# A change to a kernel

A Trainium2 kernel in Tile. Each change is traced through the code before it is run; then its result is given, and at the end why.

## The inputs

From the reference program:

~~~python
kernel_name = 'mk_adaln_d1_jaxref_r4_a8c630'
_drawn_inputs = setup_inputs
def setup_inputs(seed: int=0):
    np.random.seed(seed)
    _w = jnp.asarray
    def _L0_attn_setup():
        import jax, jax.numpy as jnp
        import numpy as np
        B, S, DIM = (2, 512, 256)
        H, DH = (16, 64)
        WIN = 128
        key = jax.random.key(seed)
        k1, k2, k3 = jax.random.split(key, 3)
        x = jax.random.normal(k1, (B, S, DIM), dtype=jnp.float32)
        Wqkv = jax.random.normal(k2, (DIM, 3 * H * DH), dtype=jnp.float32) * DIM ** (-0.5)
        Wout = jax.random.normal(k3, (H * DH, DIM), dtype=jnp.float32) * (H * DH) ** (-0.5)
        return {'x': x, 'Wqkv': Wqkv, 'Wout': Wout}
    _L0_attn_in = _L0_attn_setup()
    def _L0_ffn_setup():
        import math
        import jax, jax.numpy as jnp
        import numpy as np
        B, L, D, FF, E, K = (4, 512, 256, 1024, 8, 2)
        CAPACITY_FACTOR = 1.25
        T = B * L
        CAP = math.ceil(CAPACITY_FACTOR * T * K / E)
        key = jax.random.key(seed)
        ks = jax.random.split(key, 7)
        return {'h': jax.random.normal(ks[0], (B, L, D), dtype=jnp.float32), 'gate_w': 0.02 * jax.random.normal(ks[1], (E, D), dtype=jnp.float32), 'gate_b': jnp.zeros((E,), dtype=jnp.float32), 'W1': 0.02 * jax.random.normal(ks[2], (E, D, FF), dtype=jnp.float32), 'b1': jnp.zeros((E, FF), dtype=jnp.float32), 'W2': 0.02 * jax.random.normal(ks[3], (E, FF, D), dtype=jnp.float32), 'b2': jnp.zeros((E, D), dtype=jnp.float32)}
    _L0_ffn_in = _L0_ffn_setup()
    _L0_c = _w((lambda *s: np.random.randn(*s).astype(np.float32) * 0.05)(2, 256))
    _L0_wmod = _w((lambda *s: np.random.randn(*s).astype(np.float32) * 0.05)(256, 6 * 256) * 256 ** (-0.5))
    _d = {'L0_attn_x': _L0_attn_in['x'], 'L0_attn_Wqkv': _L0_attn_in['Wqkv'], 'L0_attn_Wout': _L0_attn_in['Wout'], 'L0_ffn_gate_w': _L0_ffn_in['gate_w'], 'L0_ffn_gate_b': _L0_ffn_in['gate_b'], 'L0_ffn_W1': _L0_ffn_in['W1'], 'L0_ffn_b1': _L0_ffn_in['b1'], 'L0_ffn_W2': _L0_ffn_in['W2'], 'L0_ffn_b2': _L0_ffn_in['b2'], 'L0_c': _L0_c, 'L0_wmod': _L0_wmod}
    _x0 = _d['L0_attn_x']
    _d['L0_attn_x'] = jax.random.normal(jax.random.fold_in(jax.random.key(seed), 1), (2, 2048, 256), dtype=_x0.dtype)
    del _x0
    return _d
def setup_inputs(seed=0):
    import zlib
    import numpy as np
    out = dict(_drawn_inputs(seed))
    spreads = {'L0_ffn_gate_b': (0.0, 0.8), 'L0_ffn_b1': (0.0, 0.8), 'L0_ffn_b2': (0.0, 0.8)}
    factors = {'L0_ffn_gate_w': 5.811, 'L0_ffn_W1': 7.522, 'L0_ffn_W2': 6.024}
    for name, (base, spread) in spreads.items():
        noise = np.random.default_rng([zlib.crc32(name.encode()), seed]).standard_normal(out[name].shape)
        drawn = base * np.exp(spread * noise) if base else spread * noise
        out[name] = jnp.asarray(drawn.astype(out[name].dtype))
    for name, factor in factors.items():
        out[name] = (out[name] * factor).astype(out[name].dtype)
    return out
~~~

## The kernel

This version passes the check below. Parts that the changes do not touch are left out, as marked.

~~~python
from contextlib import ExitStack
import concourse.bass as bass
import concourse.tile as tile
from concourse import mybir
from concourse._compat import with_exitstack
from concourse.masks import make_identity
FP = mybir.dt.float32
FR = mybir.dt.float32r
I32 = mybir.dt.int32
AF = mybir.ActivationFunctionType
ALU = mybir.AluOpType
AX = mybir.AxisListType
PSUM = bass.MemoryType.PSUM
DRAM = bass.MemoryType.DRAM
P = 128
EPS = 1e-5
MASKED = -1e30
LOG_TINY = -87.33654
BIG = 3.0e38
@with_exitstack
def adaln_block_kernel(
    ctx: ExitStack,
# ... lines 23 to 35 left out
):
    nc = tc.nc
    B, S, D = x.shape
    DH = 64
    H = wqkv.shape[1] // 3 // DH
    HD = H * DH
    E, _, FF = w1.shape
    CAP = 640
    KC = 2
    BUF = KC * CAP
    NSLOT = E * BUF
    T = B * S
    NT = T // P
    ND = D // P
    NP = H // 2
    NF = FF // P
    NB = BUF // P
    SBT = 2
    NG = NT // SBT
    GPB = S // P // SBT
    TS = SBT * P
    EARLY = 4 * P
    WIDE = 6
    QSCALE = DH ** -0.5
    ROW = D + 2 + B * E
    TOK = D
    WGT = D + 2
    xf = x.rearrange("b s d -> (b s) d")
    of = out.rearrange("b s d -> (b s) d")
    dram = ctx.enter_context(tc.tile_pool(name="dram", bufs=1, space=DRAM))
    xbuf = dram.tile([NSLOT, ROW], FP, name="xbuf", tag="xbuf")
    const = ctx.enter_context(tc.tile_pool(name="const", bufs=1))
    bigw = ctx.enter_context(tc.tile_pool(name="bigw", bufs=1))
    stage = ctx.enter_context(tc.tile_pool(name="stage", bufs=2))
    ring = {}
    def bank(name, shape=(P, 512)):
        return ring["pool"].tile(list(shape), FP, tag="ring", name=name, bufs=ring["bufs"])
    ident = const.tile([P, P], FP, name="ident")
    gbr = const.tile([P, B, D], FP, name="gbr")
    rowd = dram.tile([B, 4, D], FP, name="rowd", tag="rowd")
    b1T = const.tile([P, E * NF], FP, name="b1T")
    tri = const.tile([P, P], FP, name="tri")
    ones = const.tile([P, P], FP, name="ones")
    gwT = const.tile([P, ND, E], FP, name="gwT")
    gbias = const.tile([P, E], FP, name="gbias")
    rev = const.tile([P, E], FP, name="rev")
    pref = const.tile([P, NT + 1, KC, E], FP, name="pref")
    tokid = const.tile([P, NT], I32, name="tokid")
    shift = const.tile([P, 2], FP, name="shift")
    fill = const.tile([P, E], I32, name="fill")
    eps = const.tile([P, SBT], FP, name="eps")
    mhalf = const.tile([P, SBT], FP, name="mhalf")
    xp = ctx.enter_context(tc.tile_pool(name="xp", bufs=3))
    cl = ctx.enter_context(tc.tile_pool(name="close", bufs=2))
    small = ctx.enter_context(tc.tile_pool(name="small", bufs=3))
    rows = {}
    def load_rows(b):
        rows["at"] = cl.tile([P, 3, D], FP, tag="rows", name=f"rows_{b}", bufs=1)
        nc.sync.dma_start(
            out=rows["at"].rearrange("p i d -> p (i d)"),
            in_=rowd[b : b + 1, 0:3, :].rearrange("a i d -> a (i d)").to_broadcast([P, 3 * D]),
        )
    def split(hi, lo, raw, scale=None, eng=nc.vector, keep=False):
        if scale is None:
            parts = [nc.scalar.copy(hi, raw), eng.tensor_tensor(lo, raw, hi, ALU.subtract)]
            for p in parts if keep else ():
                tc.keep_in_program_order(p)
        else:
            nc.scalar.mul(hi, raw, scale)
            nc.vector.scalar_tensor_tensor(lo, raw, scale, hi, ALU.mult, ALU.subtract)
    def load(src, shape, name, pool=stage):
        raw = pool.tile(shape, FP, tag="raw", name=f"raw_{name}", bufs=2)
        nc.sync.dma_start(out=raw, in_=src)
        return raw
    def load_split(hi, lo, src, shape, name, scale=None, pool=stage, eng=nc.vector):
        split(hi, lo, load(src, shape, name, pool), scale, eng)
    class Expert:
        def __init__(self, e):
            self.e, self.w, self.raws, self.pieces = e, None, {}, self.steps()
        def parts(self):
            if self.w is None:
                tag = ("big", "odd")[self.e % 2]
                self.w = bigw.tile(
                    [P, 2, ND * FF + NF * D], FR, tag=tag, name=f"we_{self.e}", bufs=1
                )
            return (
                self.w[:, :, 0 : ND * FF].rearrange("p a (k f) -> p a k f", k=ND),
                self.w[:, :, ND * FF :].rearrange("p a (k d) -> p a k d", k=NF),
            )
        def get(self, i):
            e, s = self.e, slice(i % 2 * FF // 2, (i % 2 + 1) * FF // 2)
            if i < 2:
                src, shape = w1[e, :, s].rearrange("(k p) f -> p k f", p=P), [P, ND, FF // 2]
            else:
                src, shape = w2[e, s, :].rearrange("(k p) d -> p k d", p=P), [P, NF // 2, D]
            self.raws[i] = load(src, shape, f"w_{e}_{i}")
        def use(self, i):
            wa, wb = self.parts()
            if i < 2:
                s = slice(i * FF // 2, (i + 1) * FF // 2)
                hi, lo = wa[:, 0, :, s], wa[:, 1, :, s]
            else:
                s = slice((i - 2) * NF // 2, (i - 1) * NF // 2)
                hi, lo = wb[:, 0, s, :], wb[:, 1, s, :]
            split(hi, lo, self.raws.pop(i), keep=self.e > 1)
        def steps(self):
            ahead = 2 if self.e < 2 else 0
            for i in range(ahead):
                self.get(i)
            if ahead:
                yield
            for i in range(4):
                if not ahead:
                    self.get(i)
                self.use(i)
                if ahead and i + ahead < 4:
                    self.get(i + ahead)
                yield
    attn = ExitStack()
    aw = attn.enter_context(tc.tile_pool(name="attn_w", bufs=1))
    wq = bigw.tile([P, 2, ND, 3 * HD], FR, tag="big", name="wq")
    wo = aw.tile([P, 2, NP, D], FR, name="wo")
    after = aw.tile([P, P], FP, name="after")
    within = aw.tile([P, P], I32, name="within")
    kr = bigw.tile([P, 2, NP, 2 * SBT, P], FR, tag="odd", name="kr")
    cols = aw.tile([P, 2, ND, B], FP, name="cols")
    def load_x(g):
        xg = xp.tile([P, SBT, D], FP, tag="x", name=f"x_{g}")
        nc.sync.dma_start(
            out=xg, in_=xf[g * TS : (g + 1) * TS, :].rearrange("(t p) d -> p t d", p=P)
        )
        return xg
    wk = attn.enter_context(tc.tile_pool(name="work", bufs=2, reuse_waits="tile"))
    psa = attn.enter_context(tc.tile_pool(name="psa", bufs=2, space=PSUM, reuse_waits="tile"))
    ring.update(pool=psa, bufs=6)
    def norm_stats(src, name):
        mv = small.tile([P, SBT, 2], FP, tag="mv", name=f"mv_{name}")
        for t in range(SBT):
            st = small.tile([P, 6], FP, tag="st", name=f"st_{name}_{t}")
            nc.vector.bn_stats(st, src[:, t, :])
            nc.vector.bn_aggr(mv[:, t, :], st)
        ve = small.tile([P, SBT], FP, tag="ve", name=f"ve_{name}")
        nc.gpsimd.tensor_tensor(ve, mv[:, :, 1], eps, ALU.add)
        rs = small.tile([P, SBT], FP, tag="rs", name=f"rs_{name}")
        nc.gpsimd.tensor_tensor(rs, ve, mhalf, ALU.pow)
        return mv, rs
    def passes(out_, pairs, start=True, stop=True, **kw):
        last = len(pairs) - 1
        for n, ((ah, al), (bh, bl)) in enumerate(pairs):
            for i, (a, b) in enumerate(((ah, bh), (ah, bl), (al, bh))):
                nc.tensor.matmul(
                    out=out_, lhsT=a, rhs=b,
                    start=start and n == 0 and i == 0,
                    stop=stop and n == last and i == 2, **kw,
                )
    qs, vs, xs, hs = {}, {}, {}, {}
    def norm(g):
        b = g // GPB
        xg = xs[g]
        mv, rs = norm_stats(xg, f"a{g}")
        yield
        z = wk.tile([P, SBT, D], FP, tag="t2", name=f"z_{g}")
        for t in range(SBT):
            nc.vector.tensor_scalar(
                z[:, t, :], xg[:, t, :], mv[:, t, 0:1], rs[:, t : t + 1],
                ALU.subtract, ALU.mult,
            )
        yield
        tp = bank(f"tp_h{g}")
        for k in range(ND):
            for t in range(SBT):
                nc.tensor.transpose(
                    tp[:, k * TS + t * P : k * TS + (t + 1) * P], z[:, t, k * P : (k + 1) * P], ident
                )
        hT = wk.tile([P, ND, TS], FP, tag="t2", name=f"hT_{g}")
        for k in range(ND):
            nc.vector.tensor_scalar(
                hT[:, k, :], tp[:, k * TS : (k + 1) * TS],
                cols[:, 1, k, b : b + 1], cols[:, 0, k, b : b + 1], ALU.mult, ALU.add,
            )
        yield
        hh = wk.tile([P, ND, TS], FR, tag="hh", name=f"hh_{g}")
        hl = wk.tile([P, ND, TS], FR, tag="hl", name=f"hl_{g}")
        nc.scalar.copy(hh, hT)
        yield
        nc.vector.tensor_tensor(hl, hT, hh, ALU.subtract)
        hs[g] = (hh, hl)
        yield
    def project_qk(g, p2, i):
        hh, hl = hs[g]
        slot = (g % 2) * SBT
        pq = bank(f"pq_{g}_{p2}_{i}")
        for j in range(2):
            f = slice(i * HD + (2 * p2 + j) * P, i * HD + (2 * p2 + j + 1) * P)
            passes(
                pq[:, j * TS : (j + 1) * TS],
                [
                    ((wq[:, 0, k, f], wq[:, 1, k, f]), (hh[:, k, :], hl[:, k, :]))
                    for k in range(ND)
                ],
            )
        if i == 0:
            qh = wk.tile([P, 2, TS], FR, tag="qh", name=f"qh_{g}_{p2}", bufs=3)
            ql = wk.tile([P, 2, TS], FR, tag="ql", name=f"ql_{g}_{p2}", bufs=3)
            qs[g, p2] = (qh, ql)
            src, dh, dl = pq.rearrange("p (j t) -> p j t", j=2), qh, ql
        else:
            src = pq.rearrange("p (j t n) -> p j t n", j=2, t=SBT)
            dh, dl = (kr[:, n, 2 * p2 : 2 * p2 + 2, slot : slot + SBT, :] for n in range(2))
        return dh, dl, src
    def part(dh, dl, src):
        nc.scalar.copy(dh, src)
        nc.vector.tensor_tensor(dl, src, dh, ALU.subtract)
    def project_v(g, t, hf):
        hh, hl = hs[g]
        pv = bank(f"pv_{g}_{t}_{hf}")
        f = slice(2 * HD + hf * 512, 2 * HD + (hf + 1) * 512)
        passes(
            pv,
            [
                (
                    (hh[:, k, t * P : (t + 1) * P], hl[:, k, t * P : (t + 1) * P]),
                    (wq[:, 0, k, f], wq[:, 1, k, f]),
                )
                for k in range(ND)
            ],
        )
        v = wl.tile([P, 512], FP, tag=f"v{t}{hf}", name=f"v_{g}_{t}_{hf}", bufs=1 + (t or hf))
        nc.scalar.copy(v, pv)
        vs[g, t, hf] = v
    first = norm(0)
    with tc.tile_pool(name="setup", bufs=1) as sp:
        cr = sp.tile([B * ND, P], FP, name="cr")
        nc.sync.dma_start(out=cr, in_=c.rearrange("b (k p) -> (b k) p", p=P))
        xs[0] = load_x(0)
        wm = sp.tile([P, ND, 6 * D], FP, name="wm")
        wmv = wmod.rearrange("(k p) f -> p k f", p=P)
        nc.sync.dma_start(out=wm[:, :, 0 : 2 * D], in_=wmv[:, :, 0 : 2 * D])
        gw = sp.tile([E, D], FP, name="gw")
        nc.scalar.dma_start(out=gw, in_=gate_w)
        b1r = sp.tile([E * NF, P], FP, name="b1r")
        nc.scalar.dma_start(out=b1r, in_=b1.rearrange("e (k p) -> (e k) p", p=P))
        nc.scalar.dma_start(
            out=gbias, in_=gate_b.rearrange("(a e) -> a e", a=1).to_broadcast([P, E])
        )
        make_identity(nc, ident)
        nc.gpsimd.memset(ones, 1.0)
        nc.gpsimd.affine_select(
            out=tri, in_=ones, pattern=[[1, P]], compare_op=ALU.is_gt, fill=0.0,
            base=0, channel_multiplier=-1,
        )
        zero = sp.tile([P, P], FP, name="zero")
        nc.gpsimd.memset(zero, 0.0)
        nc.gpsimd.affine_select(
            out=after, in_=zero, pattern=[[-1, P]],
            compare_op=ALU.is_ge, fill=MASKED, base=0, channel_multiplier=1,
        )
        wf = sp.tile([P, P], FP, name="wf")
        nc.gpsimd.affine_select(
            out=wf, in_=ones, pattern=[[1, P]], compare_op=ALU.is_gt, fill=0.0,
            base=0, channel_multiplier=-1,
        )
        nc.vector.tensor_copy(within, wf)
        irev = sp.tile([P, E], I32, name="irev")
        nc.gpsimd.iota(irev, pattern=[[-P, E]], base=E * P, channel_multiplier=0)
        nc.vector.tensor_copy(rev, irev)
        nc.gpsimd.iota(tokid, pattern=[[P, NT]], base=0, channel_multiplier=1)
        nc.vector.memset(pref[:, 0, :, :], 0.0)
        nc.vector.memset(eps, EPS)
        nc.vector.memset(mhalf, -0.5)
        next(first)
        sg = sp.tile([B * ND, P], FP, name="sg")
        nc.scalar.activation(sg, cr, AF.Exp, scale=-1.0)
        nc.vector.tensor_scalar(sg, sg, 1.0, None, ALU.add)
        nc.vector.reciprocal(sg, sg)
        nc.vector.tensor_tensor(sg, sg, cr, ALU.mult)
        tp = bank("tp_c")
        nc.tensor.transpose(tp[:, 0 : B * ND], sg, ident[0 : B * ND, 0 : B * ND])
        scT = sp.tile([P, B, ND], FP, name="scT")
        nc.vector.tensor_copy(scT.rearrange("p b k -> p (b k)"), tp[:, 0 : B * ND])
        mc = bank("mod_cols")
        for m in range(2):
            for d in range(ND):
                o = (m * ND + d) * B
                for k in range(ND):
                    nc.tensor.matmul(
                        out=mc[:, o : o + B],
                        lhsT=wm[:, k, m * D + d * P : m * D + (d + 1) * P],
                        rhs=scT[:, :, k],
                        start=(k == 0),
                        stop=(k == ND - 1),
                    )
        colf = cols.rearrange("p m d b -> p (m d b)")
        nc.vector.tensor_copy(colf[:, 0 : ND * B], mc[:, 0 : ND * B])
        nc.vector.tensor_scalar(
            colf[:, ND * B : 2 * ND * B], mc[:, ND * B : 2 * ND * B], 1.0, None, ALU.add
        )
        for _ in first:
            pass
        for i in range(2):
            for j in range(3):
                f = slice(j * HD + i * HD // 2, j * HD + (i + 1) * HD // 2)
                load_split(
                    wq[:, 0, :, f], wq[:, 1, :, f], wqkv[:, f].rearrange("(k p) f -> p k f", p=P),
                    [P, ND, HD // 2], f"wq{i}_{j}", QSCALE if j == 0 else None,
                    pool=sp if (3 * i + j) % 2 else stage,
                    eng=nc.gpsimd if j == 1 or (i, j) == (0, 2) else nc.vector,
                )
        nc.sync.dma_start(out=wm[:, :, 2 * D :], in_=wmv[:, :, 2 * D :])
        for i in range(2):
            s = slice(i * NP // 2, (i + 1) * NP // 2)
            load_split(
                wo[:, 0, s, :], wo[:, 1, s, :],
                wout[i * HD // 2 : (i + 1) * HD // 2, :].rearrange("(k p) d -> p k d", p=P),
                [P, NP // 2, D], f"wo{i}", pool=stage if i else sp,
                eng=nc.gpsimd if i else nc.vector,
            )
        part(*project_qk(0, 0, 0))
        tp = bank("tp_g")
        for k in range(ND):
            nc.tensor.transpose(
                tp[:, k * E : (k + 1) * E], gw[:, k * P : (k + 1) * P], ident[0:E, 0:E]
            )
        nc.vector.tensor_copy(gwT.rearrange("p k e -> p (k e)"), tp[:, 0 : ND * E])
        tp = bank("tp_b1")
        nc.tensor.transpose(tp[:, 0 : E * NF], b1r, ident[0 : E * NF, 0 : E * NF])
        nc.vector.tensor_copy(b1T, tp[:, 0 : E * NF])
        wide4 = sp.tile([B, 4, D], FP, name="wide4")
        sgn = sp.tile([B, D], FP, name="sgn")
        mag = sp.tile([B, D], FP, name="mag")
        for g in range(2):
            mr = bank(f"mod_rows{g}")
            for k in range(ND):
                nc.tensor.matmul(
                    out=mr[0:B, :],
                    lhsT=scT[:, :, k],
                    rhs=wm[:, k, (2 + 2 * g) * D : (4 + 2 * g) * D],
                    start=(k == 0),
                    stop=(k == ND - 1),
                )
            gate, plain = (mr[0:B, 0:D], mr[0:B, D:]) if g == 0 else (mr[0:B, D:], mr[0:B, 0:D])
            nc.vector.tensor_scalar(sgn, gate, 0.0, 2.0, ALU.is_ge, ALU.mult)
            nc.vector.tensor_scalar(sgn, sgn, -1.0, None, ALU.add)
            nc.vector.tensor_tensor(mag, gate, sgn, ALU.mult)
            nc.vector.scalar_tensor_tensor(
                wide4[:, 3 * g, :], mag, 0.25, sgn, ALU.max, ALU.mult
            )
            if g == 0:
                nc.vector.tensor_copy(wide4[:, 1, :], plain)
            else:
                nc.vector.tensor_scalar(wide4[:, 2, :], plain, 1.0, None, ALU.add)
        nc.sync.dma_start(out=rowd, in_=wide4)
        load_rows(0)
        for b in range(B):
            nc.sync.dma_start(out=gbr[:, b, :], in_=rowd[b, 3:4, :].to_broadcast([P, D]))
        xs[1] = load_x(1)
        blank = stage.tile([P, ROW], FP, tag="raw", name="blank")
        nc.gpsimd.memset(blank, 0.0)
        nc.gpsimd.memset(blank[:, TOK : TOK + 1].bitcast(I32), 2 * T)
    def clear(i):
        for r0 in range(i * BUF, (i + 1) * BUF, CAP):
            nc.scalar.dma_start(
                out=xbuf[r0 : r0 + CAP, :].rearrange("(p n) d -> p n d", p=P),
                in_=blank.rearrange("p (a d) -> p a d", a=1).to_broadcast([P, CAP // P, ROW]),
            )
    wl = attn.enter_context(tc.tile_pool(name="work_late", bufs=2, reuse_waits="tile"))
    early = attn.enter_context(tc.tile_pool(name="early", bufs=1, reuse_waits="tile"))
    def key_blocks(g, t):
        own = (g % 2) * SBT + t
        before = (own - 1) % (2 * SBT)
        if before < own:
            return slice(before, own + 1), 0
        return slice(own, before + 1, before - own), 1
    scs, pms, mxs, dens, pTs, avs = {}, {}, {}, {}, {}, {}
    def scores(g, hp):
        first = g % GPB == 0
        qh, ql = (a[:, hp % 2, :] for a in qs[g, hp // 2])
        sc = [bank(f"sc_{g}_{hp}_{h}", (P, SBT, 2 * P)) for h in range(2)]
        for t in range(SBT):
            blk, bef = key_blocks(g, t)
            lo = P if first and t == 0 else 0
            if lo:
                blk = slice(blk.start, blk.start + 1) if bef else slice(blk.stop - 1, blk.stop)
            for i in range(3):
                for h in range(2):
                    r = slice(h * DH, (h + 1) * DH)
                    q = (qh, qh, ql)[i]
                    nc.tensor.matmul(
                        out=sc[h][:, t, lo:],
                        lhsT=q[r, t * P : (t + 1) * P],
                        rhs=kr[r, (0, 1, 0)[i], hp, blk, :],
# ... lines 427 to 429 left out
    def pack(g, hp):
        sc = scs.pop((g, hp))
        pm = wk.tile([P, 2, SBT, P], FP, tag="pm", name=f"pm_{g}_{hp}", bufs=4)
        first = g % GPB == 0
        for h in range(2):
            blocks = sc[h].rearrange("p t (n k) -> p (t n) k", n=2)
            if first:
                nc.vector.tensor_tensor(pm[:, h, 0, :], blocks[:, 1, :], after, ALU.add)
                ts, own, before = slice(1, 2), slice(3, 4), slice(2, 3)
            elif key_blocks(g, 0)[1]:
                ts, own, before = slice(0, 2), slice(0, 4, 3), slice(1, 3)
            else:
                ts, own, before = slice(0, 2), slice(1, 4, 2), slice(0, 4, 2)
            n = ts.stop - ts.start
            nc.scalar.copy(pm[:, h, ts, :], blocks[:, own, :])
            nc.vector.copy_predicated(
                pm[:, h, ts, :],
# ... lines 447 to 450 left out
    def maximum(g, hp):
        mx = small.tile([P, 2, SBT], FP, tag="mx", name=f"mx_{g}_{hp}")
        nc.vector.tensor_reduce(
            mx.rearrange("p h t -> p (h t)"), pms[g, hp].rearrange("p h t k -> p (h t) k"), AX.X,
            ALU.max, negate=True,
        )
        mxs[g, hp] = mx
    def exps(g, hp, tiles):
        pm, mx = pms[g, hp], mxs[g, hp]
        if (g, hp) not in dens:
            dens[g, hp] = small.tile([P, 2, SBT], FP, tag="den", name=f"den_{g}_{hp}", bufs=4)
        den = dens[g, hp]
        for i in tiles:
            h, t = divmod(i, SBT)
            nc.scalar.activation(
                pm[:, h, t, :], pm[:, h, t, :], AF.Exp, bias=mx[:, h, t : t + 1],
                accum_out=den[:, h, t : t + 1],
            )
    def normalize(g, hp):
        pm, den = pms[g, hp], dens.pop((g, hp))
        rd = small.tile([P, 2, SBT], FP, tag="rd", name=f"rd_{g}_{hp}")
        nc.vector.reciprocal(rd, den)
        pmv = pm.rearrange("p h t k -> p (h t) k")
        nc.gpsimd.tensor_tensor(
            pmv, pmv,
            rd.rearrange("p h (t a) -> p (h t) a", a=1).to_broadcast([P, 2 * SBT, P]),
            ALU.mult,
        )
    tps = {}
    def turn(g, hp):
        pm = pms.pop((g, hp))
        tp = bank(f"tp_{g}_{hp}", (P, 2, SBT, P))
        for h in range(2):
            for t in range(SBT):
                nc.tensor.transpose(tp[:, h, t, :], pm[:, h, t, :], ident)
        tps[g, hp] = tp
    def unpack(g, hp):
        t0 = 1 if g % GPB == 0 else 0
        n = SBT - t0
        pT = wl.tile([P, 2, SBT, 2, P], FP, tag="pT", name=f"pT_{g}_{hp}")
# ... lines 491 to 501 left out
    def values(g, hp):
# ... lines 503 to 510 left out
        for n, (v, lo, hi, q0) in enumerate(parts):
# ... lines 512 to 518 left out
        ah = wl.tile([P, TS], FR, tag="ah", name=f"ah_{nm}")
        al = wl.tile([P, TS], FR, tag="al", name=f"al_{nm}")
# ... lines 521 to 524 left out
    def out_project(g, hp):
        ah, al = avs.pop((g, hp))
        if hp == 0:
            pos[g] = psa.tile([P, SBT, D], FP, tag="po", name=f"po_{g}")
        for t in range(SBT):
            s = slice(t * P, (t + 1) * P)
            passes(
                pos[g][:, t, :],
                [((ah[:, s], al[:, s]), (wo[:, 0, hp, :], wo[:, 1, hp, :]))],
                start=(hp == 0 and t == 0), stop=(hp == NP - 1), skip_group_check=True,
            )
    def close(g):
# ... lines 537 to 541 left out
        def wide2(a):
            return a.rearrange("p (t d) -> p t d", t=1).to_broadcast([P, SBT, D])
        h2 = cl.tile([P, SBT, ROW], FP, tag="h2", name=f"h2_{g}")
# ... lines 545 to 573 left out
        h2T = cl.tile([P, SBT * ND, P], FP, tag="h2T", name=f"h2T_{g}", bufs=1)
# ... lines 575 to 583 left out
        lg = small.tile([P, SBT, E], FP, tag="lg", name=f"lg_{g}")
# ... lines 585 to 588 left out
        def tile3(name):
            return small.tile([P, SBT, E], FP, tag=name, name=f"{name}_{g}", bufs=2)
        def tile2(name, n=SBT):
            return small.tile([P, n], FP, tag=name, name=f"{name}_{g}", bufs=2)
        def wide(a):
            return a.rearrange("p (t a) -> p t a", a=1).to_broadcast([P, SBT, E])
# ... lines 595 to 603 left out
        oh = small.tile([P, SBT, KC, E], FP, tag="oh", name=f"oh_{g}")
        pick = small.tile([P, SBT, KC], FP, tag="pick", name=f"pick_{g}")
# ... lines 606 to 611 left out
            first = tile2("first")
# ... lines 613 to 628 left out
        def totals(j, o):
            nc.tensor.matmul(
                out=cnt[:, o : o + KC * E], lhsT=ones,
                rhs=pref[:, j, :, :].rearrange("p k e -> p (k e)"), start=True, stop=True,
            )
            both = small.tile([P, KC, E], FP, tag="both", name=f"both_{g}_{o}", bufs=2)
            nc.vector.tensor_scalar(
                both.rearrange("p k e -> p (k e)"), cnt[:, o : o + KC * E], float(CAP), None, ALU.min
            )
            total = small.tile([P, E], FP, tag="total", name=f"total_{g}_{o}", bufs=2)
            nc.vector.tensor_tensor(total, both[:, 0, :], both[:, 1, :], ALU.add)
            return total
# ... lines 641 to 653 left out
        counts = small.tile([P, n], FP, tag="counts", name=f"counts_{g}", bufs=2)
# ... lines 655 to 666 left out
        def own(counts, name):
            mine = small.tile([P, SBT, KC, E], FP, tag="mine", name=f"{name}_mine_{g}", bufs=2)
            nc.vector.tensor_tensor(mine, counts, oh, ALU.mult)
            r = tile2(name, SBT * KC)
            nc.vector.tensor_reduce(r, mine.rearrange("p t k e -> p (t k) e"), AX.X, ALU.add)
            return r
        kept = small.tile([P, SBT, KC, E], FP, tag="kept", name=f"kept_{g}", bufs=2)
# ... lines 674 to 696 left out
        sslot = small.tile([P, SBT * KC], I32, tag="sslot", name=f"sslot_{g}")
# ... lines 698 to 717 left out
    LAG = 2
# ... lines 719 to 723 left out
    NI = len(items)
    xts, xTs, hms, yps, b2s = {}, {}, {}, {}, {}
    def narrow(q):
        return q > NI - NB // 2 + 1
    def load_b2(e):
        pool = mp if e else const
        b2s[e] = pool.tile([P, D], FP, tag="b2", name=f"b2_{e}")
        nc.sync.dma_start(out=b2s[e], in_=b2[e : e + 1, :].to_broadcast([P, D]))
    def load_slots(q, more=0):
        e, tiles = items[q]
        hi = items[q + more][1].stop
        m = hi - tiles.start
        if q < 2:
            xt = (cl if q else early).tile([P, m, ROW], FP, tag="xt", name=f"xt_{q}", bufs=1)
        else:
            w = WIDE if m > 4 or not more else 4
            xt = mp.tile([P, w, ROW], FP, tag=f"xt{w}", name=f"xt_{q}", bufs=1 if w == 4 else 2)
        r0 = (E - e) * BUF - hi * P
# ... lines 742 to 747 left out
    def turn_slots(q, n0):
        tiles = items[q][1]
        if n0 == 0:
# ... lines 751 to 753 left out
            xTs[q] = [
                (mp if q else early).tile([P, ND, w * P], FR, tag=f"xT{i}{w}", name=f"xT{i}_{q}")
# ... lines 756 to 771 left out
    def first_layer(q, f):
# ... lines 773 to 776 left out
        W = len(tiles) * P
        pool, w, bufs = (mp, WIDE * P, 1) if q else (early, W, 1)
        per = w // W
        if f % per == 0:
            first_layer.at = [
                pool.tile([P, w], FR, tag=f"hm{i}", name=f"hm{i}_{q}_{f}", bufs=2 + bufs)
# ... lines 783 to 786 left out
        r = pool.tile([P, w], FP, tag="r", name=f"r_{q}_{f}", bufs=1)
        nw = (W + 511) // 512
        for i in range(nw):
            s = slice(i * W // nw, (i + 1) * W // nw)
            if q:
                ph = pm_.tile([P, 512], FP, tag="ph", name=f"ph_{q}_{f}_{i}", bufs=3)
# ... lines 793 to 809 left out
    def second_layer(q, f, only=None):
# ... lines 811 to 814 left out
        if q not in yps:
            if q:
                yps[q] = [
                    pm_.tile([P, 2, D], FP, tag=f"y{i}", name=f"y{i}_{q}")
                    for i in range((len(tiles) + two - 1) // two)
                ]
            else:
                yps[q] = [psa.tile([P, 2, D], FP, tag="po", name="y0")]
        for n in range(len(tiles)):
            if only is not None and n != only:
                continue
            s = slice(n * P, (n + 1) * P)
            passes(
                yps[q][n // two][:, n % two, :],
                [((hh[:, s], hl[:, s]), (wb[:, 0, f, :], wb[:, 1, f, :]))],
                start=(f == 0 and n % two == 0), stop=(f == NF - 1), skip_group_check=True,
            )
    scales = {}
    def scale_of(q, n):
        o = WGT + items[q][0]
        pool = mp if q else early
        gw_ = pool.tile([P, D], FP, tag="gw", name=f"gw_{q}_{n}", bufs=6 if q else 1)
        wt = [xts[q][:, n, o + b * E : o + b * E + 1] for b in range(B)]
        scaled = nc.scalar.mul(gw_, gbr[:, 0, :], wt[0])
        if q not in (0, 1, 5):
            tc.keep_in_program_order(scaled)
        nc.vector.scalar_tensor_tensor(gw_, gbr[:, 1, :], wt[1], gw_, ALU.mult, ALU.add)
        tok = pool.tile([P, 1], I32, tag="tok", name=f"tok_{q}_{n}", bufs=7 if q else 1)
        nc.gpsimd.tensor_copy(tok, xts[q][:, n, TOK : TOK + 1].bitcast(I32))
        return gw_, tok
    given = {}
    ready = []
    def results(q, n0, m):
        e = items[q][0]
        two = 1 if narrow(q) else 2
        if q:
            ys = mp.tile([P, 2, D], FP, tag="ys", name=f"ys_{q}_{n0}", bufs=4)
        else:
            ys = early.tile([P, 2, D], FP, tag="ys", name=f"ys_{q}_{n0}")
        nc.vector.tensor_tensor(
            ys[:, 0:m, :], yps[q][n0 // two][:, 0:m, :],
            b2s[e].rearrange("p (a d) -> p a d", a=1).to_broadcast([P, m, D]), ALU.add,
        )
        ready.extend((q, n0 + i, ys[:, i, :]) for i in range(m))
    def give():
        for q, n, y in ready:
            gw_, tok = scales.pop((q, n)) if q else scale_of(q, n)
            (nc.vector if items[q][0] == E - 1 else nc.gpsimd).tensor_tensor(y, y, gw_, ALU.mult)
            add = nc.gpsimd.indirect_dma_start(
                out=of,
                out_offset=bass.IndirectOffsetOnAxis(
                    ap=tok[:, 0:1], axis=0
                ),
                in_=y,
                in_offset=None,
                bounds_check=T - 1,
                oob_is_err=False,
                compute_op=ALU.add,
            )
            ins = add.ins
            for other in given.get(q, ()):
                tc.declare_no_dep(ins, other, reason="different rows")
            given.setdefault(q, []).append(ins)
        ready.clear()
    NU = NG * NP
    NW = NU // 2
    VALUES = [[(0, 0)], [(1, 0)], [(0, 1)], [(1, 1)]]
    LAST_VALUES = [[(0, 0), (1, 0)], [(0, 1)], [], []]
    NORM = ["0B", "1A", "1H", "2A", "2B"]
    CLOSE = ["0H", "1A", "1B", "2H", "3H", "4A", "4B", "5H", "6A", "6B", "6C"]
    LATE = {
        NG - 3: ["0H", "1A", "1B", "2B", "2H", "3A", "3B", "3H", "3C", "3C", "3C"],
        NG - 2: ["0H", "1A", "1B", "2B", "2H", "2C", "3A", "3B", "3M", "3C", "3C"],
        NG - 1: ["0H"],
    }
    places = {}
    def place(work, w, at):
        for a in at:
            places.setdefault((w + int(a[0]), a[1]), []).append(work)
    for g in range(NG):
        if g:
            place(norm(g), (g - 1) * (NP // 2), NORM)
        last = close(g)
        place(last, g * (NP // 2) + 6, LATE.get(g, CLOSE))
    def layers(q):
        for f in range(NF + LAG):
            if f < NF:
                first_layer(q, f)
            if f >= LAG:
                second_layer(q, f - LAG)
            n = f - 6 if q == 1 else f
            if q and 0 <= n < len(items[q][1]):
                scales[q, n] = scale_of(q, n)
            yield
        for n0 in range(0, len(items[q][1]), 2):
            results(q, n0, 2)
    def first_item():
        load_b2(0)
        load_slots(0)
        yield
        turn_slots(0, 0)
        yield
        yield from layers(0)
    experts = {e: Expert(e) for e in range(2)}
    first = first_item()
    place(experts[0].pieces, NW - 4, "0A 2B 2C 3B 3C".split())
    place(experts[1].pieces, NW - 1, "0B 1B 1C 2M 3A".split())
    place(first, NW - 2, "0A 1H 1S 2B 2H 2V 3B 3H 3V 4A".split())
    def go(w, at):
        for work in places.pop((w, at), ()):
            next(work, None)
    def pair(w):
        return [divmod(u, NP) for u in (2 * w, 2 * w + 1)] if 0 <= w < NW else [None, None]
    def iteration(w):
        g, p2 = divmod(w, NP // 2)
        if p2 == NP // 2 - 1 and g + 2 < NG:
            xs[g + 2] = load_x(g + 2)
        for i in range(2 * w - 2, 2 * w):
            if 0 <= i < E:
                clear(i)
        new, old, turned, done = pair(w), pair(w - 1), pair(w - 2), pair(w - 3)
        ahead = [divmod(i, NP // 2) for i in range(w + 1, NW if w == NW - 3 else w + 2) if i < NW]
        if w == NW - 2:
            ahead = []
        if w == NW - 2:
            project_v(g, 1, 1)
# ... lines 941 to 945 left out
        go(w, "A")
        q = [project_qk(*a, 0) for a in ahead[:1]]
        if old[1]:
            exps(*old[1], [0])
        for a in q:
            part(*a)
        if turned[1]:
            turn(*turned[1])
# ... lines 954 to 959 left out
        go(w, "B")
        k = [project_qk(*a, 1) for a in ahead[:1]]
        if old[1]:
            normalize(*old[1])
        for a in k:
            part(*a)
        for a in ahead[1:]:
            for i in range(2):
                part(*project_qk(*a, i))
        if done[0]:
            out_project(*done[0])
        if w < NW:
            for a in VALUES[p2] if g + 1 < NG else LAST_VALUES[p2]:
                project_v(g, *a)
        go(w, "M")
# ... lines 975 to 990 left out
            exps(*new[0], [0, 1])
        if turned[1]:
            values(*turned[1])
        if new[0]:
            exps(*new[0], [2, 3])
        go(w, "V")
    part(*project_qk(0, 0, 1))
    everything = {mybir.EngineType.PE, mybir.EngineType.Activation, mybir.EngineType.DVE, mybir.EngineType.Pool, mybir.EngineType.SP}
    order = tc.manual_schedule(engines=everything)
    order.__enter__()
    for w in range(NW + 3):
        iteration(w)
    next(last)
    next(first)
    next(last)
    next(first)
    next(first, None)
    give()
    attn.close()
    mp = ctx.enter_context(tc.tile_pool(name="moe", bufs=2, reuse_waits="tile"))
    pm_ = ctx.enter_context(tc.tile_pool(name="pmoe", bufs=1, space=PSUM, reuse_waits="tile"))
    ring.update(pool=pm_, bufs=2)
    load_slots(1)
    load_slots(5)
# ... lines 1015 to 1017 left out
    for f in range(NF + LAG + 1):
        next(second, None)
        next(last, None)
        if f in (6, 8):
            turn_slots(5, f - 6)
# ... lines 1023 to 1025 left out
    for f in range(NF + LAG + 1):
        next(third, None)
        if f == 0:
            give()
        if f == 6:
            turn_slots(2, 0)
    order.__exit__(None, None, None)
    def item(q, steps):
        m = len(items[q][1])
        for f in range(NF + (0 if narrow(q) else LAG)):
            if f < NF:
                first_layer(q, f)
            for step in steps.get(f, ()):
                step()
            if f >= LAG and not narrow(q):
                second_layer(q, f - LAG)
            n = f - 1 if q > 1 else f - 5
# ... lines 1043 to 1054 left out
    def do(f, *a):
        return lambda: f(*a)
    def start_expert(e):
        if e < E and e not in experts:
            experts[e] = Expert(e)
            load_b2(e)
    def piece(e):
        start_expert(e)
        if e < E:
            next(experts[e].pieces, None)
    def fills():
        _, v = nc.values_load_multi_w_load_instructions(
            fill[0:1, 0:E], min_val=0, max_val=BUF
        )
        filled.extend(v)
    def further(q):
        e, tiles = items[q]
        with tc.If(filled[e] > tiles.start * P):
            more = q + 1 < NI and items[q + 1][0] == e
            item(q, {3: [do(turn_slots, q + 1, 0)]} if more else {})
            if more:
                further(q + 1)
# ... lines 1077 to 1098 left out
_INS = [
# ... lines 1100 to 1102 left out
def kernel(**inputs):
# ... lines 1104 to 1108 left out
    for name in _INS:
        a = _np.ascontiguousarray(inputs[name])
        arrays[f"in_{name}_dram"] = a
        args.append(
            nc.dram_tensor(f"in_{name}_dram", a.shape, mybir.dt.from_np(a.dtype), kind="ExternalInput").ap()
        )
    shape = arrays["in_L0_attn_x_dram"].shape
    args.append(nc.dram_tensor("out_0_dram", shape, FP, kind="ExternalOutput").ap())
# ... lines 1117 to 1121 left out
~~~

## The check

Each version is built for the chip and then run in the instruction-level simulator with its race detector on. The run must end, and the outputs must be finite and agree with the reference within bounds. A version can fail by a data race, a semaphore race, a deadlock, NaN or inf, wrong values, a read of memory that it has not written, or a refusal by the build. The simulator fills memory that was never written with NaN and refuses most reads of bytes that still belong to an earlier tile. Tile gives a tile its slot at its first write; tiles of one tag take their slots in the order in which the code first writes them, while other ready work may be reordered; a deadlock over slots is found when the kernel is built.

## Change 1, to the kernel above

~~~diff
--- before.py
+++ after.py
@@ -103,12 +103,10 @@
         else:
             nc.scalar.mul(hi, raw, scale)
             nc.vector.scalar_tensor_tensor(lo, raw, scale, hi, ALU.mult, ALU.subtract)
-    def load(src, shape, name, pool=stage):
-        raw = pool.tile(shape, FP, tag="raw", name=f"raw_{name}", bufs=2)
+    def load(src, shape, name, pool=stage, bufs=2):
+        raw = pool.tile(shape, FP, tag="raw", name=f"raw_{name}", bufs=bufs)
         nc.sync.dma_start(out=raw, in_=src)
         return raw
-    def load_split(hi, lo, src, shape, name, scale=None, pool=stage, eng=nc.vector):
-        split(hi, lo, load(src, shape, name, pool), scale, eng)
     class Expert:
         def __init__(self, e):
             self.e, self.w, self.raws, self.pieces = e, None, {}, self.steps()
@@ -207,6 +205,7 @@
                 nc.tensor.transpose(
                     tp[:, k * TS + t * P : k * TS + (t + 1) * P], z[:, t, k * P : (k + 1) * P], ident
                 )
+        yield
         hT = wk.tile([P, ND, TS], FP, tag="t2", name=f"hT_{g}")
         for k in range(ND):
             nc.vector.tensor_scalar(
@@ -263,6 +262,12 @@
         v = wl.tile([P, 512], FP, tag=f"v{t}{hf}", name=f"v_{g}_{t}_{hf}", bufs=1 + (t or hf))
         nc.scalar.copy(v, pv)
         vs[g, t, hf] = v
+    everything = {
+        mybir.EngineType.PE, mybir.EngineType.Activation, mybir.EngineType.DVE,
+        mybir.EngineType.Pool, mybir.EngineType.SP,
+    }
+    order = tc.manual_schedule(engines=everything)
+    order.__enter__()
     first = norm(0)
     with tc.tile_pool(name="setup", bufs=1) as sp:
         cr = sp.tile([B * ND, P], FP, name="cr")
@@ -271,13 +276,39 @@
         wm = sp.tile([P, ND, 6 * D], FP, name="wm")
         wmv = wmod.rearrange("(k p) f -> p k f", p=P)
         nc.sync.dma_start(out=wm[:, :, 0 : 2 * D], in_=wmv[:, :, 0 : 2 * D])
+        def columns(n):
+            i, j = divmod(n, 3)
+            return slice(j * HD + i * HD // 2, j * HD + (i + 1) * HD // 2)
+        raws = {}
+        def get(n):
+            raws[n] = load(
+                wqkv[:, columns(n)].rearrange("(k p) f -> p k f", p=P), [P, ND, HD // 2],
+                f"wq{n}", sp, 5,
+            )
+        def high(n):
+            if n % 3:
+                nc.scalar.copy(wq[:, 0, :, columns(n)], raws[n])
+            else:
+                nc.scalar.mul(wq[:, 0, :, columns(n)], raws[n], QSCALE)
+        def low(n):
+            hi, lo = (wq[:, m, :, columns(n)] for m in range(2))
+            if n % 3:
+                nc.vector.tensor_tensor(lo, raws[n], hi, ALU.subtract)
+            else:
+                nc.vector.scalar_tensor_tensor(lo, raws[n], QSCALE, hi, ALU.mult, ALU.subtract)
+        for n in range(3):
+            get(n)
         gw = sp.tile([E, D], FP, name="gw")
-        nc.scalar.dma_start(out=gw, in_=gate_w)
+        nc.sync.dma_start(out=gw, in_=gate_w)
         b1r = sp.tile([E * NF, P], FP, name="b1r")
-        nc.scalar.dma_start(out=b1r, in_=b1.rearrange("e (k p) -> (e k) p", p=P))
-        nc.scalar.dma_start(
+        nc.sync.dma_start(out=b1r, in_=b1.rearrange("e (k p) -> (e k) p", p=P))
+        nc.sync.dma_start(
             out=gbias, in_=gate_b.rearrange("(a e) -> a e", a=1).to_broadcast([P, E])
         )
+        nc.sync.dma_start(out=wm[:, :, 2 * D :], in_=wmv[:, :, 2 * D :])
+        xs[1] = load_x(1)
+        for n in range(3, 5):
+            get(n)
         make_identity(nc, ident)
         nc.gpsimd.memset(ones, 1.0)
         nc.gpsimd.affine_select(
@@ -304,15 +335,21 @@
         nc.vector.memset(eps, EPS)
         nc.vector.memset(mhalf, -0.5)
         next(first)
+        blank = stage.tile([P, ROW], FP, tag="raw", name="blank", bufs=2)
+        nc.gpsimd.memset(blank, 0.0)
+        nc.gpsimd.memset(blank[:, TOK : TOK + 1].bitcast(I32), 2 * T)
         sg = sp.tile([B * ND, P], FP, name="sg")
         nc.scalar.activation(sg, cr, AF.Exp, scale=-1.0)
         nc.vector.tensor_scalar(sg, sg, 1.0, None, ALU.add)
         nc.vector.reciprocal(sg, sg)
         nc.vector.tensor_tensor(sg, sg, cr, ALU.mult)
+        next(first)
         tp = bank("tp_c")
         nc.tensor.transpose(tp[:, 0 : B * ND], sg, ident[0 : B * ND, 0 : B * ND])
         scT = sp.tile([P, B, ND], FP, name="scT")
         nc.vector.tensor_copy(scT.rearrange("p b k -> p (b k)"), tp[:, 0 : B * ND])
+        next(first)
+        next(first)
         mc = bank("mod_cols")
         for m in range(2):
             for d in range(ND):
@@ -325,32 +362,24 @@
                         start=(k == 0),
                         stop=(k == ND - 1),
                     )
+        high(0)
+        low(0)
         colf = cols.rearrange("p m d b -> p (m d b)")
         nc.vector.tensor_copy(colf[:, 0 : ND * B], mc[:, 0 : ND * B])
         nc.vector.tensor_scalar(
             colf[:, ND * B : 2 * ND * B], mc[:, ND * B : 2 * ND * B], 1.0, None, ALU.add
         )
+        next(first)
+        high(1)
         for _ in first:
             pass
-        for i in range(2):
-            for j in range(3):
-                f = slice(j * HD + i * HD // 2, j * HD + (i + 1) * HD // 2)
-                load_split(
-                    wq[:, 0, :, f], wq[:, 1, :, f], wqkv[:, f].rearrange("(k p) f -> p k f", p=P),
-                    [P, ND, HD // 2], f"wq{i}_{j}", QSCALE if j == 0 else None,
-                    pool=sp if (3 * i + j) % 2 else stage,
-                    eng=nc.gpsimd if j == 1 or (i, j) == (0, 2) else nc.vector,
-                )
-        nc.sync.dma_start(out=wm[:, :, 2 * D :], in_=wmv[:, :, 2 * D :])
-        for i in range(2):
-            s = slice(i * NP // 2, (i + 1) * NP // 2)
-            load_split(
-                wo[:, 0, s, :], wo[:, 1, s, :],
-                wout[i * HD // 2 : (i + 1) * HD // 2, :].rearrange("(k p) d -> p k d", p=P),
-                [P, NP // 2, D], f"wo{i}", pool=stage if i else sp,
-                eng=nc.gpsimd if i else nc.vector,
-            )
+        low(1)
+        high(2)
         part(*project_qk(0, 0, 0))
+        low(2)
+        high(3)
+        part(*project_qk(0, 0, 1))
+        get(5)
         tp = bank("tp_g")
         for k in range(ND):
             nc.tensor.transpose(
@@ -360,6 +389,10 @@
         tp = bank("tp_b1")
         nc.tensor.transpose(tp[:, 0 : E * NF], b1r, ident[0 : E * NF, 0 : E * NF])
         nc.vector.tensor_copy(b1T, tp[:, 0 : E * NF])
+        low(3)
+        high(4)
+        low(4)
+        high(5)
         wide4 = sp.tile([B, 4, D], FP, name="wide4")
         sgn = sp.tile([B, D], FP, name="sgn")
         mag = sp.tile([B, D], FP, name="mag")
@@ -384,20 +417,26 @@
                 nc.vector.tensor_copy(wide4[:, 1, :], plain)
             else:
                 nc.vector.tensor_scalar(wide4[:, 2, :], plain, 1.0, None, ALU.add)
+        low(5)
         nc.sync.dma_start(out=rowd, in_=wide4)
         load_rows(0)
         for b in range(B):
             nc.sync.dma_start(out=gbr[:, b, :], in_=rowd[b, 3:4, :].to_broadcast([P, D]))
-        xs[1] = load_x(1)
-        blank = stage.tile([P, ROW], FP, tag="raw", name="blank")
-        nc.gpsimd.memset(blank, 0.0)
-        nc.gpsimd.memset(blank[:, TOK : TOK + 1].bitcast(I32), 2 * T)
-    def clear(i):
-        for r0 in range(i * BUF, (i + 1) * BUF, CAP):
-            nc.scalar.dma_start(
+    def clear():
+        for r0 in range(0, NSLOT, CAP):
+            nc.sync.dma_start(
                 out=xbuf[r0 : r0 + CAP, :].rearrange("(p n) d -> p n d", p=P),
                 in_=blank.rearrange("p (a d) -> p a d", a=1).to_broadcast([P, CAP // P, ROW]),
             )
+    def load_output():
+        for i in range(2):
+            s = slice(i * NP // 2, (i + 1) * NP // 2)
+            raw = load(
+                wout[i * HD // 2 : (i + 1) * HD // 2, :].rearrange("(k p) d -> p k d", p=P),
+                [P, NP // 2, D], f"wo{i}",
+            )
+            yield
+            split(wo[:, 0, s, :], wo[:, 1, s, :], raw)
     wl = attn.enter_context(tc.tile_pool(name="work_late", bufs=2, reuse_waits="tile"))
     early = attn.enter_context(tc.tile_pool(name="early", bufs=1, reuse_waits="tile"))
     def key_blocks(g, t):
@@ -880,7 +919,7 @@
     NW = NU // 2
     VALUES = [[(0, 0)], [(1, 0)], [(0, 1)], [(1, 1)]]
     LAST_VALUES = [[(0, 0), (1, 0)], [(0, 1)], [], []]
-    NORM = ["0B", "1A", "1H", "2A", "2B"]
+    NORM = ["0B", "1A", "1H", "1H", "2A", "2B"]
     CLOSE = ["0H", "1A", "1B", "2H", "3H", "4A", "4B", "5H", "6A", "6B", "6C"]
     LATE = {
         NG - 3: ["0H", "1A", "1B", "2B", "2H", "3A", "3B", "3H", "3C", "3C", "3C"],
@@ -929,9 +968,6 @@
         g, p2 = divmod(w, NP // 2)
         if p2 == NP // 2 - 1 and g + 2 < NG:
             xs[g + 2] = load_x(g + 2)
-        for i in range(2 * w - 2, 2 * w):
-            if 0 <= i < E:
-                clear(i)
         new, old, turned, done = pair(w), pair(w - 1), pair(w - 2), pair(w - 3)
         ahead = [divmod(i, NP // 2) for i in range(w + 1, NW if w == NW - 3 else w + 2) if i < NW]
         if w == NW - 2:
@@ -994,10 +1030,11 @@
         if new[0]:
             exps(*new[0], [2, 3])
         go(w, "V")
-    part(*project_qk(0, 0, 1))
-    everything = {mybir.EngineType.PE, mybir.EngineType.Activation, mybir.EngineType.DVE, mybir.EngineType.Pool, mybir.EngineType.SP}
-    order = tc.manual_schedule(engines=everything)
-    order.__enter__()
+    outputs = load_output()
+    next(outputs)
+    xs[2] = load_x(2)
+    clear()
+    place(outputs, 1, ["0A", "0C"])
     for w in range(NW + 3):
         iteration(w)
     next(last)
~~~

### Trace

1. The hunks, in order.
 - `load` gains `bufs`, and `load_split` goes. Tag "raw".
 - `norm` gains a `yield` between the transposes into `tp_h{g}` and the `hT` arithmetic.
 - `manual_schedule` over five engines is entered before setup.
 - `columns/get/high/low` replace the `wq` loop. `raw` in pool `sp` now has 5 slots of 4 KiB.
 - The small loads, the rest of `wm` and `xs[1]` move to the sync queue and come earlier.
 - `blank` moves up, into the stage tag "raw".
 - `next(first)` is added once after the `sg` product, twice after the `scT` copy and once after the `colf` writes.
 - `high(0)`…`low(5)` are spread over setup, and `project_qk(0, 0, 1)` moves into setup.
 - `clear()` covers all of `xbuf` from sync, and the per-iteration calls go.
 - `load_output` is a generator for `wo`.
 - `NORM` gets a sixth entry.
 - `xs[2]` is loaded before the main loop.

2. `load` and the users of `load_split`. Expert weights call `load(src, shape, f"w_{e}_{i}")`, so they get stage and bufs=2 as before. Both callers of `load_split` (`wq` and `wo`) are removed in the same diff. No undefined name results.

3. `wq` pieces. `columns(n)` with divmod(n, 3): n=0 gives columns 0:512 (q, first half), n=1 gives 1024:1536 (k), n=2 gives 2048:2560 (v), n=3 gives 512:1024, n=4 gives 1536:2048 and n=5 gives 2560:3072. All 3072 columns are covered once. `n % 3 == 0` selects the scaled form, matching `QSCALE if j == 0`. Each `high(n)` comes before `low(n)`: 0, 0, 1, 1, 2, 2, 3, 3, 4, 4, 5, 5.

4. Slots for those pieces. `get(0..4)` fill the five `sp` slots. `get(5)` needs one back; `raws[0]` has its last read in `low(0)`, which stands before `get(5)`. Sync waits on earlier DVE work, so there is no cycle. `project_qk(0, 0, 0)` reads q columns 0:256 (piece 0) and `project_qk(0, 0, 1)` reads 1024:1280 (piece 1). `low(1)` is issued before both. That closes.

5. Space in `sp`: three extra 4 KiB slots add 12 KiB. Setup is then about 41 KiB (20 raw, 12 `wm`, 4 `wide4`, the rest small). `work_late` and `early` open only after `sp` closes. Their printed tiles alone (seven `v` slots at 2 KiB, two `pT` at 4 KiB, the `xT`, `hm`, `ah` and `al` tiles) come to a comparable size. No total can be formed from the printed lines, so nothing is claimed.

6. `norm` by hand for g=0, counting yields.
 - Yield 1: after `norm_stats(xg, ...)`.
 - Yield 2: after the `z` loop.
 - Yield 3: the new one, after the four transposes.
 - Yield 4: after `hT`.
 - Yield 5: after `nc.scalar.copy(hh, hT)`.
 - Yield 6: after `hl` and `hs[g]`.

 `NORM` has six entries, "0B 1A 1H 1H 2A 2B", so later groups are complete.

7. The calls in setup, in text order.
 - The kept `next(first)` after `nc.vector.memset(mhalf, -0.5)` runs to yield 1: statistics of `xs[0]`.
 - The added `next(first)` after the `sg` product runs to yield 2: `z`.
 - After `nc.vector.tensor_copy(scT..., tp[:, 0 : B * ND])` the first added call runs to yield 3: transposes.
 - The second added call runs to yield 4: the two `tensor_scalar` instructions that write `hT`.

 Question: what does `hT` read, and is it written by then?

8. The `hT` line takes `cols[:, 1, k, b : b + 1], cols[:, 0, k, b : b + 1], ALU.mult, ALU.add`, with b=0 and k=0,1. The only printed writers of `cols` go through `colf`: `nc.vector.tensor_copy(colf[:, 0 : ND * B], mc[:, 0 : ND * B])` and the `tensor_scalar` that adds 1.0. Both stand after the `mc` matmuls, `high(0)` and `low(0)`, so they follow the fourth `next(first)`. The declaration `cols = aw.tile(...)` writes nothing.

9. Could the old order have hidden this? In the old code one call reached the statistics, and `for _ in first: pass` after the `colf` writes ran all the rest, `hT` included. Now the `hT` instructions are traced before any write of `cols`. Dependencies come from access history in trace order, so the later `colf` writes become write-after-read and are held behind the `hT` reads. The DVE stream is also in manual program order, and the Trainium skill gives the Vector queue as strict FIFO. No schedule puts the write first.

10. Could hidden code write `cols` earlier? The left-out lines before setup are 23 to 35, inside the function signature. The stretch from the `cols` declaration to the fourth call is printed in full, and its only `cols` uses are `norm`'s reads. The read therefore meets bytes that no instruction has written. `aw` is a bufs=1 pool opened just before, and `cols` has no earlier generation.

11. The remaining `next(first)`, after the `colf` writes, only makes `hh` from the bad `hT`, and the `for` loop makes `hl`. Nothing recomputes `hT` for group 0, so the bad value would flow into q, k and v of tokens 0 to 255.

12. `wo`: `next(outputs)` loads `wo0`; at w=1 "A" it is split and `wo1` is loaded; at "C" `wo1` is split. The first `out_project` is at w=3. `wo1` can take the slot of `blank`, whose 16 readers in `clear()` (10240 / 640) are on the same sync queue before it. `go(w, "C")` is not printed, but "3C" is an existing place name.

13. `xs[2]`: iteration w=3 (g=0, p2=3) still runs `xs[g + 2] = load_x(g + 2)`, so `x_2` is loaded twice with three "x" slots. Question: does the second load wait on `x_0`, possibly still needed by `close(0)` from w=6, while `norm(2)` wants it at w=4? The first `x_2` has no reader, so its slot can return to the free pool as soon as its load is done. `close`'s reads are left out. This stays a secondary risk.

14. Ranking. The read of `cols` before its first write is certain on every schedule and is met early in setup. The duplicate `x_2` load is uncertain. The forecast is a failure by a read of never-written memory. The NaN that such bytes hold would be its visible consequence if the read itself were let through.

Verdict before the run: it reads memory that it has not written, or goes out of bounds (chance of passing: 4 in 100).

### Result

The version read memory that it had not written, or went out of bounds.

~~~text
RuntimeError: Attempt to read data for sbuf tensor cols_99 (id: 25) accessed memory that's uninitialized
~~~

## Trying a fix

Steps 7, 8 and 10 found it: `cols_99` is the tile `cols`, read by the `hT` arithmetic in the fourth `next(first)`, before the `colf` writes. That call must follow both writes; the third, for the transposes, may stay before `mc`.

~~~diff
--- before.py
+++ after.py
@@ -350,5 +350,4 @@
         nc.vector.tensor_copy(scT.rearrange("p b k -> p (b k)"), tp[:, 0 : B * ND])
         next(first)
-        next(first)
         mc = bank("mod_cols")
         for m in range(2):
@@ -370,4 +369,5 @@
             colf[:, ND * B : 2 * ND * B], mc[:, ND * B : 2 * ND * B], 1.0, None, ALU.add
         )
+        next(first)
         next(first)
         high(1)
~~~

The fourth advance of `first` now follows both `colf` writes, so `hT` waits for written columns; the fifth still makes `hh` and the loop makes `hl`. The transposes keep their early place. Ring and `t2` tiles keep their order of first writes, and no space is added. The failing version already passed the build, which speaks against a slot deadlock from the duplicate `x_2`. Later faults that the early read hid remain the risk. Chance of passing: 88 in 100.

The patched version passed the check.

The run confirms that group 0's `hT` now finds `cols` written, and that the double load of `x_2`, still in the code, breaks nothing in this check; the patched version was not run on a chip. The patch cures the fault. It gives up only the early place of the `hT` instructions, which could not stand ahead of the `colf` writes; they now also follow `low(0)` on the Vector engine. A call just after the `colf` writes but ahead of `high(0)`, with those writes moved up, would be another place.

## Why change 1 failed

The rule that decides the case is that a read needs an earlier write in the text: dependencies follow traced order, so a write traced later waits for the read instead of feeding it. It comes from the code and the message. Before the change, `for _ in first: pass` after the `colf` writes protected these lines. A chip would be harmed too: by the code, `hT` would be computed from whatever bytes `cols` held.

The trace in hindsight. Steps 6 to 10 decided it, and they hold: the yield count, the call count, `hT` traced ahead of the `colf` writes, and no earlier writer.

Step 1 is wrong in two lines. Only the small loads `gw`, `b1r` and `gbias` move to the sync queue, and they do not come earlier: they now stand behind `get(0)` to `get(2)`. The rest of `wm` and `xs[1]` were on that queue already and only come earlier. `blank` moves up, but it was in the stage tag "raw" before. Step 5 summed only the setup pool and left the whole space open; the patched version keeps the same pools and tiles and was built, so they fit.

Step 12's `go(w, "C")` and step 13's reads in `close` rest on left-out lines. Step 13's double load of `x_2` is real in the printed code: `xs[2]` before the loop and again at w=3, g=0. The patched version keeps both loads and passed, so the secondary risk did not come about in this check. The first of the two loads has no reader and is redundant.

To carry over. When a generator gains a `yield`, or its `next` calls are added or moved, count which segment each call issues and check that every tile the segment reads has its write earlier in the text.
